# A change to a kernel

A Trainium2 kernel in raw Bass. Each change is traced through the code before it is run; then its result is given, and at the end why.

## The inputs

From the reference program:

~~~python
kernel_name = 'mk_gnn_resnorm_d1_gnn_r8_62d724'
~~~

The reference program's inputs, by name, type and shape:

~~~text
x: float32 [8192, 256]
src: int32 [131072]
dst: int32 [131072]
edge_attr_64: float32 [131072, 64]
L0_gnn_w_e: float32 [64, 256]
L0_gnn_b_e: float32 [256]
L0_gnn_w1: float32 [256, 256]
L0_gnn_b1: float32 [256]
L0_gnn_w2: float32 [256, 256]
L0_gnn_b2: float32 [256]
L0_gnn_bn1_g: float32 [256]
L0_gnn_bn1_b: float32 [256]
L0_gnn_in_w: float32 [768, 256]
L0_gnn_in_b: float32 [768]
L0_gnn_out_w: float32 [256, 256]
L0_gnn_out_b: float32 [256]
L0_gnn_bn2_g: float32 [256]
L0_gnn_bn2_b: float32 [256]
L0_gnn_m_w1: float32 [256, 512]
L0_gnn_m_b1: float32 [512]
L0_gnn_m_w2: float32 [512, 256]
L0_gnn_m_b2: float32 [256]
L0_gnn_bn3_g: float32 [256]
L0_gnn_bn3_b: float32 [256]
~~~

## The kernel

This version passes the check below. Parts that the changes do not touch are left out, as marked.

~~~python
from contextlib import ExitStack
import concourse.bass as bass
from concourse import mybir
fp32 = mybir.dt.float32
f32r = mybir.dt.float32r
i32 = mybir.dt.int32
ALU = mybir.AluOpType
ACT = mybir.ActivationFunctionType
AX = mybir.AxisListType
N, C, E, ED = 8192, 256, 131072, 64
H, NPG = 4, 32
DH = C // H
CC = C // 128
P = 128
TG = 8
GE = TG * P
NG = E // GE
PG = TG // 2
NP = NG * PG
IT = 32
GI = NG // IT
TI = GI * PG // 2
ND = NP // 2
NB = N // IT
NX = 8
NM = 8
NEA = 3
AHEAD = 3
XB = 16
XB_ROWS = N // XB // P
XB_PAIR = XB * PG + 16
SLACK = 1
BN_SCALE = 1.0 / (1.0 + 1e-5) ** 0.5
LN_EPS = 1e-5
PER = N // NG
V_INB, V_B1, V_B2, V_G1, V_A1, V_OB, V_G2, V_A2, V_MB1, V_MB2, V_G3, V_A3 = (
    0, 6, 8, 10, 12, 14, 16, 18, 20, 24, 26, 28)
NV = 30
NODE_TURNS = 13
LAST_START = ND + 3
NODE_START = [TI * (j + 2) - 1 for j in range(IT - 1)] + [LAST_START]
TURNS = LAST_START + NODE_TURNS
EA_PE = XB_PAIR // PG + 1
def nodes_in(turn):
    return [(j, turn - at) for j, at in enumerate(NODE_START) if 0 <= turn - at < NODE_TURNS]
def heads_in(turn):
    return [(i, turn - TI * i + 1) for i in range(IT) if 0 <= turn - TI * i + 1 < 2 * TI]
class Kept:
    pass
def gnn_layer(nc, t, out):
    k = Kept()
    k.t, k.out = t, out
    k.sum_dram = nc.dram_tensor("sum_dram", (N, C), fp32, kind="Internal").ap()
    k.oT_dram = nc.dram_tensor("oT_dram", (IT, P, CC, NB), fp32, kind="Internal").ap()
    k.xb_dram = nc.dram_tensor("xb_dram", (N, C), fp32, kind="Internal").ap()
    with ExitStack() as ctx:
        def sb(name, shape, dt=fp32):
            return ctx.enter_context(nc.sbuf_tensor(name, shape, dt))
        k.bank = [ctx.enter_context(nc.psum_tensor(f"bank{n}", [P, 512], fp32)) for n in range(6)]
        k.EA, k.G = k.bank[0:4], k.bank[4]
        k.both = ctx.enter_context(nc.psum_tensor("both", [P, 1024], fp32))
        k.X = [k.both[:, 0:512], k.bank[5], k.both[:, 512:1024]]
        k.aggT = sb("aggT", [P, CC, N])
        k.ident, k.iota = sb("ident", [P, P]), sb("iota", [P, P])
        k.even, k.eps = sb("even", [P, 1]), sb("eps", [P, 1])
        k.vecT = sb("vecT", [P, NV])
        k.s12 = sb("s12", [P, 8])
        k.c0, k.c3, k.mb1 = sb("c0", [P, CC]), sb("c3", [P, CC]), sb("mb1", [P, 4])
        k.fold = sb("fold", [P, CC])
        k.base_i, k.bad_i = sb("base_i", [P, P], i32), sb("bad_i", [P, 1], i32)
        k.lohi = sb("lohi", [P, 6])
        k.srcs = sb("srcs", [P, NG * TG], i32)
        k.rel = sb("rel", [P, NG, TG])
        k.we = sb("we", [P, C])
        k.be_rows = sb("be_rows", [P, C])
        k.xrow = sb("xrow", [P, 2, XB_ROWS, C])
        k.iwT, k.owT = sb("iwT", [P, CC, 3 * C]), sb("owT", [P, CC, C])
        k.w1, k.w2 = sb("w1", [P, CC, C]), sb("w2", [P, CC, C])
        k.m1, k.m2 = sb("m1", [P, CC, 2 * C]), sb("m2", [P, 4, C])
        k.xg = sb("xg", [P, NX, 2 * C])
        k.ea = sb("ea", [P, NEA, 4 * P])
        k.mh, k.ml = sb("mh", [P, NM, 2 * C], f32r), sb("ml", [P, NM, 2 * C], f32r)
        k.onehot = sb("onehot", [P, 2, TG, P], f32r)
        k.agg = sb("agg", [P, C])
        k.xT = sb("xT", [P, 3, CC, NB])
        k.qT, k.kT = sb("qT", [P, CC, NB]), sb("kT", [P, CC, NB])
        k.vn = sb("vn", [P, 2, C])
        k.dif, k.ex = sb("dif", [P, 2 * H, NPG]), sb("ex", [P, 2 * H, NPG])
        k.prob, k.probT = sb("prob", [P, 2 * H, NPG]), sb("probT", [P, 2 * H, P])
        k.mx, k.sm, k.rs = sb("mx", [P, 2 * H]), sb("sm", [P, 2 * H]), sb("rs", [P, 2 * H])
        k.oT = sb("oT", [P, 2, CC, NB])
        k.h1, k.o, k.z = sb("h1", [P, CC, NB]), sb("o", [P, CC, NB]), sb("z", [P, CC, NB])
        k.h2 = sb("h2", [P, 4, NB])
        k.xn, k.y = sb("xn", [P, 2, 2, C]), sb("y", [P, 1, 2, C])
        k.dst_g = k.h2[:, :, :].rearrange("p c n -> p (c n)").bitcast(i32)
        k.dst_p = k.oT[:, :, :, :].rearrange("p a c (g t) -> p (a c g) t", t=TG).bitcast(i32)
        k.gammas = k.xn[:, :, :, :].rearrange("p a b c -> p (a b) c")[:, 0:3, :]
        k.r = k.y[:, 0, :, :]
        k.stats, k.mv = sb("stats", [P, 2, 6]), sb("mv", [P, 2, 2])
        k.logv, k.root = sb("logv", [P, 2]), sb("root", [P, 2])
        k.rstd, k.fix = sb("rstd", [P, 2]), sb("fix", [P, 2])
        program(nc, k)
def program(nc, k):
    t, EA, G, X = k.t, k.EA, k.G, k.X
    aggT, ident, vecT, s12 = k.aggT, k.ident, k.vecT, k.s12
    xg, ea, mh, ml, onehot = k.xg, k.ea, k.mh, k.ml, k.onehot
    with ExitStack() as ctx:
        def sem(name):
            return ctx.enter_context(nc.semaphore(name))
        s_src, s_src2, s_dstg, s_dstp = (sem(f"s_{n}_loaded") for n in (
            "src", "src_rest", "dst_groups", "dst_tiles"))
        s_we, s_vec, s_in, s_ow, s_w1, s_w2, s_m1, s_m2, s_gam = (
            sem(f"s_{n}_loaded") for n in ("we", "vectors", "in_w", "out_w", "w1", "w2",
                                           "m1", "m2", "gammas"))
        s_ber = sem("s_be_rows_loaded")
        s_xrow = [sem(f"s_x_part_{n}") for n in range(2)]
        s_xadd, s_xbst = sem("s_be_added"), [sem(f"s_xb_stored_{n}") for n in range(2)]
        s_ident, s_set, s_own = sem("s_ident"), sem("s_banks_set"), sem("s_setup_chain")
        s_base, s_baseT = sem("s_base_made"), sem("s_base_spread")
        s_scaled, s_fold, s_c0, s_mc = (sem(n) for n in ("s_weights_scaled", "s_v_bias_folded",
                                                         "s_c0_made", "s_m1_c0"))
        s_bias = sem("s_biases_made")
        s_ea = [sem(f"s_edge_attr_{n}") for n in range(NEA)]
        s_xg = [sem(f"s_gathered_{n}") for n in range(NX)]
        s_seedv = sem("s_x_b_e_seeded")
        s_seed, s_prod, s_mh, s_ml = (sem(n) for n in ("s_x_seeded", "s_ea_product", "s_msg_high",
                                                       "s_msg_low"))
        s_seg, s_agg, s_aggT, s_added = (sem(n) for n in (
            "s_group_summed", "s_agg_copied", "s_agg_transposed", "s_agg_added"))
        s_oh = sem("s_onehot_made")
        s_pre = [sem(f"s_agg_preloaded_{n}") for n in range(2)]
        s_xT = [sem(f"s_xT_loaded_{n}") for n in range(3)]
        s_qc, s_v, s_vc = sem("s_q_k_copied"), sem("s_v"), sem("s_v_copied")
        s_sc, s_dif, s_exp, s_prob, s_soft = (sem(n) for n in (
            "s_scores", "s_scores_shifted", "s_exp", "s_probs", "s_softmax_chain"))
        s_av, s_oc = sem("s_attention_out"), sem("s_attention_out_copied")
        s_ost = [sem(f"s_oT_stored_{n}") for n in range(2)]
# ... lines 138 to 150 left out
        def _(sp):
            def load_ea(n):
                if n >= NEA:
                    sp.wait_ge(s_prod, 2 * (n - NEA) + 2)
                sp.dma_start(ea[:, n % NEA, :], t["ea"][n, :, :]).then_inc(s_ea[n % NEA], 16)
            def load_xT(i):
                if i >= 3:
                    sp.wait_ge(s_o, i - 2)
                    sp.wait_ge(s_v, i - 2)
                sp.dma_start(k.xT[:, i % 3, :, :], t["xT"][i, :, :, :]).then_inc(s_xT[i % 3], 16)
            def preload(i):
                if i >= 2:
                    sp.wait_ge(s_pre[i % 2], 16 * (i // 2))
                sp.dma_start(aggT[:, :, i * NB:(i + 1) * NB],
                             t["xT"][i, :, :, :]).then_inc(s_pre[i % 2], 16)
# ... lines 166 to 176 left out
            def load_part(m):
                if m >= 2:
                    sp.wait_ge(s_xbst[m % 2], 16 * (m // 2))
                sp.dma_start(k.xrow[:, m % 2, :, :], x_parts[m, :, :, :]).then_inc(s_xrow[m % 2], 16)
# ... lines 181 to 214 left out
            def stored():
                for n in range(2):
                    sp.wait_ge(s_out[n], 16 * (IT // 2))
                    sp.wait_ge(s_ost[n], 16 * (IT // 2))
            with sp.If(sp.value_load(k.bad_i[0:1, 0:1], min_val=0, max_val=1) > 0):
                stored()
                sp.sem_inc(s_go, 1)
# ... lines 222 to 224 left out
        def _(pool):
            nc.gpsimd.memset(ident[:, :], 0.0).then_inc(s_ident, 1)
            pool.wait_ge(s_ident, 1)
            nc.gpsimd.affine_select(out=ident[:, :], in_=ident[:, :], compare_op=ALU.not_equal,
                                    fill=1.0, base=0, pattern=[[-1, P]],
                                    channel_multiplier=1).then_inc(s_ident, 1)
            nc.gpsimd.iota(k.iota[:, :], [[1, P]], base=0, channel_multiplier=0,
                           allow_small_or_imprecise_dtypes=True).then_inc(s_ident, 1)
            nc.gpsimd.iota(k.even[:, :], [[1, 1]], base=0, channel_multiplier=PER,
                           allow_small_or_imprecise_dtypes=True).then_inc(s_ident, 1)
            for q in range(NP):
                if q == 0:
                    pool.wait_ge(s_src, 16)
                if q == 8 * PG:
                    pool.wait_ge(s_src2, 16)
                if q == XB_PAIR:
                    for n in range(2):
                        pool.wait_ge(s_xbst[n], 16 * (XB // 2))
                if NX <= q < XB_PAIR + NX:
                    pool.wait_ge(s_seedv, q - NX + 1)
                if q >= XB_PAIR + NX:
                    pool.wait_ge(s_seed, q - NX + 1 - XB_PAIR)
                for n in range(2):
                    at = 2 * q + n
                    pool.indirect_dma_start(
                        xg[:, q % NX, n * C:(n + 1) * C], None,
                        t["x"] if q < XB_PAIR else k.xb_dram[:, :],
                        bass.IndirectOffsetOnAxis(k.srcs[:, at:at + 1], 0)
                    ).then_inc(s_xg[q % NX], 16)
            with pool.If(pool.value_load(k.bad_i[0:1, 0:1], min_val=0, max_val=1) > 0):
                pool.wait_ge(s_go, 1)
                general_pool(nc, k, g, pool)
        @block.scalar
        def _(act):
            nc.scalar.preload_act_table_set("natural_log_exp_and_others")
            act.dma_start(k.be_rows[:, :], t["be_rows"]).then_inc(s_ber, 16)
            act.dma_start(k.we[:, :], t["we"]).then_inc(s_we, 16)
            act.dma_start(vecT[:, :], t["vec"]).then_inc(s_vec, 16)
            act.dma_start(k.iwT[:, :, :], t["in_w"]).then_inc(s_in, 16)
            act.dma_start(k.gammas[:, :, :], t["gammas"]).then_inc(s_gam, 16)
            act.dma_start(k.owT[:, :, :], t["out_w"]).then_inc(s_ow, 16)
            act.dma_start(k.w1[:, :, :], t["w1"]).then_inc(s_w1, 16)
            act.dma_start(k.w2[:, :, :], t["w2"]).then_inc(s_w2, 16)
            act.dma_start(k.m1[:, :, :], t["m1"]).then_inc(s_m1, 16)
            act.dma_start(k.m2[:, :, :], t["m2"]).then_inc(s_m2, 16)
            def seed(q):
                act.wait_ge(s_xg[q % NX], 32 * (q // NX + 1))
                act.wait_ge(s_ml, q - 3)
                nc.scalar.copy(EA[q % 4][:, :], xg[:, q % NX, :]).then_inc(s_seed, 1)
            def high(q):
                act.wait_ge(s_prod, q // 2 + 1)
                nc.scalar.activation(mh[:, q % NM, :], EA[q % 4][:, :], ACT.Relu
                                     ).then_inc(s_mh, 1)
            def copy_agg(n):
                act.wait_ge(s_seg, n + 1)
                nc.scalar.copy(k.agg[:, :], G[:, 0:C]).then_inc(s_agg, 1)
            def biased(to, of, bias, func):
                for c in range(CC):
                    ins = nc.scalar.activation(to[:, c, :], of[:, c * NB:(c + 1) * NB], func,
                                               bias=bias[:, c:c + 1])
                return ins
            def attention(i, step):
# ... lines 287 to 291 left out
                if step == 6:
                    act.wait_ge(s_dif, i + 1)
                    nc.scalar.activation(k.ex[:, :, :], k.dif[:, :, :], ACT.Exp,
                                         scale=DH ** -0.5).then_inc(s_exp, 1)
                if step == 9:
# ... lines 297 to 307 left out
            def node(j, step):
                A, B, L, M, D = (X[1], X[1], X[1], X[2], X[2]) if j < IT - 1 else (
                    EA[0], EA[1], EA[2], EA[0], EA[1])
                if step == 1:
                    if j >= IT - 2:
                        act.wait_ge(s_p1, j + 1)
                    biased(k.h1, A, vecT[:, V_B1:V_B1 + 2], ACT.Relu).then_inc(s_h1, 1)
                if step == 5:
                    act.wait_ge(s_o, j + 1)
                    if j == 0:
                        act.wait_ge(s_bias, 1)
                    if j >= IT - 2:
                        act.wait_ge(s_p4, j)
# ... lines 321 to 327 left out
                        act.wait_ge(s_p3, 2 * j + half + 1)
                    biased(k.h2[:, 2 * half:2 * half + 2, :], (L, M)[half],
                           k.mb1[:, 2 * half:2 * half + 2], ACT.Relu).then_inc(s_h2, 1)
                if step == 11:
                    act.wait_ge(s_mv, j + 1)
                    if j >= IT - 3:
                        act.wait_ge(s_rs, 3 * j)
                    nc.scalar.activation(k.logv[:, :], k.mv[:, :, 1], ACT.Ln, bias=k.eps[:, 0:1]
                                         ).then_inc(s_log, 1)
                    act.wait_ge(s_log, j + 1)
                    nc.scalar.activation(k.root[:, :], k.logv[:, :], ACT.Exp, scale=-0.5
                                         ).then_inc(s_root, 1)
            for turn in range(TURNS):
                a, b = 2 * turn, 2 * turn + 1
                for q in (a + 2, b + 2):
                    if XB_PAIR <= q < NP:
                        seed(q)
                for q in (a, b):
                    if q < NP:
                        high(q)
                if turn % 2 == 1 and 3 <= turn <= 2 * NG + 1:
                    copy_agg(turn // 2 - 1)
                n = turn // 2 + 1
                if turn % 2 == 0 and EA_PE <= n < NG:
                    act.wait_ge(s_ea[n % NEA], 16 * (n // NEA + 1))
                for i, step in heads_in(turn):
                    attention(i, step)
                for j, step in nodes_in(turn):
                    node(j, step)
            with act.If(act.value_load(k.bad_i[0:1, 0:1], min_val=0, max_val=1) > 0):
                act.wait_ge(s_go, 1)
                general_scalar(nc, k, g, act)
        @block.vector
        def _(dve):
            made = [0]
            def step_of(ins):
                ins.then_inc(s_own, 1)
                made[0] += 1
            def settle():
                dve.wait_ge(s_own, made[0])
            def seed(q):
                dve.wait_ge(s_xg[q % NX], 32 * (q // NX + 1))
                if q < 4:
                    dve.wait_ge(s_set, 1)
                else:
                    dve.wait_ge(s_ml, q - 3)
                nc.vector.tensor_tensor(
                    EA[q % 4][:, :].rearrange("p (t c) -> p t c", c=C),
                    k.be_rows[:, :].unsqueeze(1).to_broadcast([P, 2, C]),
                    xg[:, q % NX, :].rearrange("p (t c) -> p t c", c=C), ALU.add
                ).then_inc(s_seedv, 1)
            lo, hi, base, bad, span, off = (k.lohi[:, n:n + 1] for n in range(6))
            dve.wait_ge(s_ident, 4)
            step_of(nc.vector.tensor_copy(G[:, 2 * P:3 * P], k.iota[:, :]))
            nc.vector.memset(k.eps[:, :], LN_EPS)
            step_of(nc.vector.memset(k.probT[:, :, :], 0.0))
            dve.wait_ge(s_ber, 16)
            seed(0)
            seed(1)
            dve.wait_ge(s_dstg, 16)
            nc.vector.tensor_reduce(hi, k.dst_g[:, :], AX.X, ALU.max)
            step_of(nc.vector.tensor_reduce(lo, k.dst_g[:, :], AX.X, ALU.min))
            settle()
            step_of(nc.vector.tensor_scalar(base, lo, float(N - P), None, ALU.min))
            settle()
            nc.vector.tensor_tensor(span, hi, base, ALU.subtract)
            nc.vector.tensor_tensor(bad, lo, k.even[:, :], ALU.subtract)
            step_of(nc.vector.tensor_tensor(off, base, k.even[:, :], ALU.subtract))
            settle()
            nc.vector.tensor_scalar(span, span, float(P - 1), None, ALU.is_gt)
            nc.vector.tensor_scalar(bad, bad, float(-PER * SLACK), None, ALU.is_lt)
            step_of(nc.vector.tensor_scalar(off, off, float(AHEAD * NB - (GI - 1) * PER - P), None,
                                            ALU.is_gt))
            settle()
            step_of(nc.vector.tensor_tensor(bad, bad, span, ALU.max))
            settle()
            nc.vector.tensor_tensor(bad, bad, off, ALU.max).then_inc(s_base, 1)
            dve.wait_ge(s_baseT, 1)
            dve.wait_ge(s_dstp, 16)
            step_of(nc.vector.tensor_tensor(
                k.rel[:, :, :], k.dst_p[:, :, :],
                X[0][:, 0:P].unsqueeze(2).to_broadcast([P, NG, TG]), ALU.subtract))
            nc.vector.tensor_copy(k.base_i[:, :], X[0][:, 0:P])
            step_of(nc.vector.tensor_reduce(span, X[0][:, P:2 * P], AX.X, ALU.max))
            settle()
            nc.vector.tensor_copy(k.bad_i[:, :], span)
            def weights(turn):
                if turn == 1:
                    dve.wait_ge(s_gam, 16)
                    dve.wait_ge(s_ow, 16)
                    dve.wait_ge(s_w2, 16)
                    dve.wait_ge(s_m2, 16)
                    for n, (w, blocks) in enumerate(((k.w2, CC), (k.owT, CC), (k.m2, 4))):
                        ins = nc.vector.scalar_tensor_tensor(
                            w[:, :, :], w[:, :, :], BN_SCALE,
                            k.gammas[:, n:n + 1, :].to_broadcast([P, blocks, C]),
                            ALU.mult, ALU.mult)
                    ins.then_inc(s_scaled, 1)
                    dve.wait_ge(s_vec, 16)
                    for n, v in enumerate((V_G1, V_G2, V_G3)):
                        ins = nc.vector.tensor_scalar(s12[:, 2 * n:2 * n + 2], vecT[:, v:v + 2],
                                                      BN_SCALE, None, ALU.mult)
                    step_of(ins)
                if turn == 2:
                    settle()
                    nc.vector.tensor_tensor(s12[:, 6:8], s12[:, 0:2], s12[:, 2:4], ALU.add)
                    nc.vector.tensor_tensor(k.c0[:, :], s12[:, 0:2], vecT[:, V_B2:V_B2 + 2],
                                            ALU.mult)
                    nc.vector.tensor_tensor(k.fold[:, :], s12[:, 2:4], vecT[:, V_OB:V_OB + 2],
                                            ALU.mult)
                    step_of(nc.vector.tensor_tensor(k.c3[:, :], vecT[:, V_A1:V_A1 + 2],
                                                    vecT[:, V_A2:V_A2 + 2], ALU.add))
                    settle()
                    step_of(nc.vector.tensor_tensor(k.c0[:, :], k.c0[:, :], k.fold[:, :], ALU.add))
                    settle()
                    step_of(nc.vector.tensor_tensor(k.c0[:, :], k.c0[:, :], k.c3[:, :], ALU.add))
                    settle()
                    dve.wait_ge(s_fold, 1)
                    nc.vector.tensor_tensor(k.c0[:, :], k.c0[:, :], X[1][:, 0:2], ALU.add
                                            ).then_inc(s_c0, 1)
                    dve.wait_ge(s_c0, 1)
                    step_of(nc.vector.tensor_tensor(k.c3[:, :], k.c0[:, :],
                                                    vecT[:, V_MB2:V_MB2 + 2], ALU.add))
                    settle()
                    step_of(nc.vector.tensor_tensor(k.c3[:, :], k.c3[:, :], s12[:, 4:6], ALU.mult))
                    settle()
                    nc.vector.tensor_tensor(k.c3[:, :], k.c3[:, :], vecT[:, V_A3:V_A3 + 2],
                                            ALU.add)
                if turn == 3:
                    dve.wait_ge(s_mc, 1)
                    nc.vector.tensor_tensor(k.mb1[:, :], X[1][:, 4:8], vecT[:, V_MB1:V_MB1 + 4],
                                            ALU.add).then_inc(s_bias, 1)
            def low(q):
                dve.wait_ge(s_mh, q + 1)
                nc.vector.scalar_tensor_tensor(ml[:, q % NM, :], EA[q % 4][:, :], 0.0,
                                               mh[:, q % NM, :].bitcast(fp32), ALU.max,
                                               ALU.subtract).then_inc(s_ml, 1)
            def add_be(n):
                dve.wait_ge(s_xrow[n % 2], 16 * (n // 2 + 1))
                part = k.xrow[:, n % 2, :, :]
                nc.vector.tensor_tensor(
                    part, k.be_rows[:, :].unsqueeze(1).to_broadcast([P, XB_ROWS, C]), part, ALU.add).then_inc(s_xadd, 1)
            def make_onehot(n):
                nc.vector.tensor_tensor(
                    onehot[:, n % 2, :, :],
                    G[:, 2 * P:3 * P].unsqueeze(1).to_broadcast([P, TG, P]),
                    k.rel[:, n, :].unsqueeze(2).to_broadcast([P, TG, P]),
                    ALU.is_equal).then_inc(s_oh, 1)
            def add_agg(n):
# ... lines 477 to 487 left out
                nc.vector.tensor_tensor(window,
                                        G[:, 0:C].rearrange("p (c n) -> p c n", n=P),
                                        window, ALU.add).then_inc(s_added, 1)
            def attention(i, step):
                quarter = [slice(n * NPG, (n + 1) * NPG) for n in range(P // NPG)]
# ... lines 493 to 504 left out
                if step == 7:
# ... lines 506 to 511 left out
                    dve.wait_ge(s_soft, 4 * i + 3)
                    nc.vector.tensor_tensor(k.prob[:, :, :], k.ex[:, :, :],
                                            k.rs[:, :].unsqueeze(2).to_broadcast([P, 2 * H, NPG]),
                                            ALU.mult).then_inc(s_soft, 1)
                    dve.wait_ge(s_soft, 4 * i + 4)
                    for g in quarter:
                        ins = nc.vector.transpose(k.probT[g, :, g], k.prob[g, :, :])
                    ins.then_inc(s_prob, 1)
            def node(j, step):
                B, D = (X[1], X[2]) if j < IT - 1 else (EA[1], EA[1])
                if step == 4:
# ... lines 523 to 526 left out
                    for c in range(CC):
                        ins = nc.vector.scalar_tensor_tensor(
                            k.o[:, c, :], k.xT[:, j % 3, c, :], s12[:, 6 + c:7 + c],
                            B[:, c * NB:(c + 1) * NB], ALU.mult, ALU.add)
                    ins.then_inc(s_o, 1)
                if step == 9:
# ... lines 533 to 536 left out
                    nc.vector.tensor_tensor(k.r[:, :, :].rearrange("p b c -> p (b c)"), D[:, :],
                                            k.xn[:, j % 2, :, :].rearrange("p b c -> p (b c)"),
                                            ALU.add).then_inc(s_r, 1)
                if step == 10:
                    dve.wait_ge(s_r, j + 1)
# ... lines 542 to 548 left out
                if step == 11:
                    var = k.mv[:, :, 1]
                    dve.wait_ge(s_root, j + 1)
                    nc.vector.scalar_tensor_tensor(k.fix[:, :], k.root[:, :], -0.5, k.root[:, :],
                                                   ALU.mult, ALU.mult).then_inc(s_rs, 1)
                    dve.wait_ge(s_rs, 3 * j + 1)
                    nc.vector.scalar_tensor_tensor(k.fix[:, :], var, LN_EPS, k.fix[:, :],
                                                   ALU.add, ALU.mult).then_inc(s_rs, 1)
                    dve.wait_ge(s_rs, 3 * j + 2)
                    nc.vector.scalar_tensor_tensor(k.rstd[:, :], k.fix[:, :], 1.5, k.root[:, :],
                                                   ALU.add, ALU.mult).then_inc(s_rs, 1)
                    dve.wait_ge(s_rs, 3 * j + 3)
                    for b in range(2):
                        ins = nc.vector.tensor_scalar(k.y[:, 0, b, :], k.r[:, b, :],
                                                      k.mv[:, b, 0:1], k.rstd[:, b:b + 1],
                                                      ALU.subtract, ALU.mult)
                    ins.then_inc(s_y, 1)
            add_be(0)
            make_onehot(0)
            for turn in range(TURNS):
                a, b = 2 * turn, 2 * turn + 1
                for q in (a + 2, b + 2):
                    if q < XB_PAIR:
                        seed(q)
                n = turn // 2
                if turn % 2 == 0 and n >= 1:
                    if 2 <= n < NG + 2:
                        add_agg(n - 2)
                    if n < XB:
                        add_be(n)
                    if n < NG:
                        make_onehot(n)
                for q in (a, b):
                    if q < NP:
                        low(q)
                if turn < TI:
# ... lines 585 to 587 left out
                for j, step in nodes_in(turn):
                    node(j, step)
            with dve.If(dve.value_load(k.bad_i[0:1, 0:1], min_val=0, max_val=1) > 0):
                dve.wait_ge(s_go, 1)
                general_vector(nc, k, g, dve)
        @block.tensor
        def _(pe):
            def product(to, blocks, stationary, moving, start=True, stop=True):
                for c in range(blocks):
                    ins = nc.tensor.matmul(to, stationary(c), moving(c),
                                           start=start and c == 0, stop=stop and c == blocks - 1)
                return ins
            pe.wait_ge(s_ident, 2)
            for b in EA:
                for n in range(4):
                    ins = nc.tensor.matmul(b[:, n * P:(n + 1) * P], ident[:, :], ident[:, :],
                                           start=n == 0, stop=n == 3, skip_group_check=True)
            ins.then_inc(s_set, 1)
            pe.wait_ge(s_base, 1)
            nc.tensor.transpose(X[0][:, 0:P], k.lohi[:, 2:3].to_broadcast([P, P]), ident[:, :])
            nc.tensor.transpose(X[0][:, P:2 * P], k.lohi[:, 3:4].to_broadcast([P, P]), ident[:, :]
                                ).then_inc(s_baseT, 1)
            pe.wait_ge(s_we, 16)
            def products(d):
                n, h = d // 2, d % 2
                if h == 0 and n < EA_PE:
                    pe.wait_ge(s_ea[n % NEA], 16 * (n // NEA + 1))
                if 2 * d < XB_PAIR:
                    pe.wait_ge(s_seedv, 2 * d + 2)
                else:
                    pe.wait_ge(s_seed, 2 * d + 2 - XB_PAIR)
                for two in range(2):
                    for pair in range(2):
                        rows = slice(pair * ED, (pair + 1) * ED)
                        at = (2 * h + two) * P
                        ins = nc.tensor.matmul(EA[(2 * d + pair) % 4][:, two * C:(two + 1) * C],
                                               ea[rows, n % NEA, at:at + P], k.we[rows, :],
                                               start=False, stop=True,
                                               skip_group_check=True)
                ins.then_inc(s_prod, 1)
            def sum_group(n):
                if n == NG - 1:
                    pe.wait_ge(s_ml, NP)
                    pe.wait_ge(s_added, n)
                else:
                    pe.wait_ge(s_oh, n + 2)
                for tile in range(TG):
                    q, two = PG * n + tile // 2, tile % 2
                    for half in (mh, ml):
                        ins = nc.tensor.matmul(G[:, 0:C], onehot[:, n % 2, tile, :],
                                               half[:, q % NM, two * C:(two + 1) * C],
                                               start=tile == 0 and half is mh,
                                               stop=tile == TG - 1 and half is ml)
                ins.then_inc(s_seg, 1)
            def transpose_agg(n):
                pe.wait_ge(s_agg, n + 1)
                for c in range(CC):
                    ins = nc.tensor.transpose(G[:, c * P:(c + 1) * P],
                                              k.agg[:, c * P:(c + 1) * P], ident[:, :])
                ins.then_inc(s_aggT, 1)
            def weights(turn):
                if turn == 2:
                    pe.wait_ge(s_scaled, 1)
                    pe.wait_ge(s_vec, 16)
                    for b in range(CC):
                        ins = product(X[1][:, b:b + 1], CC,
                                      lambda c: k.owT[:, c, b * P:(b + 1) * P],
                                      lambda c: vecT[:, V_INB + 4 + c:V_INB + 5 + c])
                    ins.then_inc(s_fold, 1)
                if turn == 3:
                    pe.wait_ge(s_c0, 1)
                    pe.wait_ge(s_m1, 16)
                    for b in range(4):
                        ins = product(X[1][:, 4 + b:5 + b], CC,
                                      lambda c: k.m1[:, c, b * P:(b + 1) * P],
                                      lambda c: k.c0[:, c:c + 1])
                    ins.then_inc(s_mc, 1)
            def attention(i, step):
                xT = k.xT[:, i % 3, :, :]
                if step in (2, 3):
                    if step == 2:
                        pe.wait_ge(s_xT[i % 3], 16 * (i // 3 + 1))
                    if step == 3 and i >= 3:
                        pe.wait_ge(s_r, i - 2)
                    for n, b in ((1, 0),) if step == 2 else ((1, 1), (0, 0), (0, 1)):
                        if i == 0 and step == 2:
                            pe.wait_ge(s_in, 16)
                        if i >= 1 and step == 2:
                            pe.wait_ge(s_vc, i)
                        o = n * C + b * P
                        product((X[2], X[0])[n][:, b * NB:(b + 1) * NB], CC,
                                lambda c: k.iwT[:, c, o:o + P], lambda c: xT[:, c, :])
                if step == 5:
                    pe.wait_ge(s_qc, i + 1)
                    for b in range(2):
                        row = slice(b * P, (b + 1) * P)
                        for h in range(H):
                            at, c = DH * (h % 2), h // 2
                            col = (2 * b + c) * P
                            ins = nc.tensor.matmul(X[2 * (h % 2)][:, col:col + P],
                                                   k.qT[at:at + DH, c, row], k.kT[at:at + DH, c, row],
                                                   start=True, stop=True)
                    ins.then_inc(s_sc, 1)
                if step in (7, 8):
# ... lines 692 to 699 left out
                if step == 10:
# ... lines 701 to 705 left out
                    for b in range(2):
                        for h in range(H):
                            at, col = DH * (h % 2), h // 2 * NB + b * P
                            ins = nc.tensor.matmul(X[1][at:at + DH, col:col + P],
                                                   k.vn[:, b, h * DH:(h + 1) * DH],
                                                   k.probT[:, H * (h % 2) + 2 * b + h // 2, :],
                                                   start=True, stop=True)
                    ins.then_inc(s_av, 1)
            def node(j, step):
                A, B, L, M, D = (X[1], X[1], X[1], X[2], X[2]) if j < IT - 1 else (
                    EA[0], EA[1], EA[2], EA[0], EA[1])
                if step == 0:
                    if j == 0:
# ... lines 719 to 727 left out
                if step == 4:
# ... lines 729 to 731 left out
                    for b in range(CC):
                        to = B[:, b * NB:(b + 1) * NB]
                        product(to, CC, lambda c: k.owT[:, c, b * P:(b + 1) * P],
                                lambda c: k.oT[:, j % 2, c, :], stop=False)
                        ins = product(to, CC, lambda c: k.w2[:, c, b * P:(b + 1) * P],
                                      lambda c: k.h1[:, c, :], start=False)
# ... lines 738 to 779 left out
class General:
    TILES, BLOCKS = E // P, N // P
# ... lines 782 to 797 left out
    def buffers(k):
        b = Kept()
        rows = k.xg
        b.rows_x, b.rows_s, b.msg = rows[:, 0, 0:C], rows[:, 0, C:2 * C], rows[:, 1, 0:C]
        b.block_rows, b.we = rows[:, 1, C:2 * C], rows[:, 2, 0:C]
        b.same, b.same_low = rows[:, 2, C:C + P], rows[:, 2, C + P:C + 2 * P]
        b.below, b.feat, b.featT = rows[:, 3, 0:P], rows[:, 3, P:P + ED], rows[:, 3, 2 * P:3 * P]
        b.dst_f, b.to_f, b.earlier = (rows[:, 4, n:n + 1] for n in range(3))
        b.src_i, b.dst_i, b.to_i = (k.dst_g[:, n:n + 1] for n in range(3))
        return b
def general_sync(nc, k, g, sp):
# ... lines 809 to 814 left out
    sp.dma_start(b.we[0:ED, :], t["we"][0:ED, :]).then_inc(g.we, 16)
    sp.dma_start(b.we[ED:ED + 1, :], t["be_rows"][0:1, :]).then_inc(g.we, 16)
    with sp.Fori(0, g.TILES) as n:
        sp.wait_ge(g.free, n + 1)
# ... lines 819 to 839 left out
    sp.wait_ge(g.out, 16 * IT + 16)
def general_pool(nc, k, g, pool):
    b, t = General.buffers(k), k.t
    nc.gpsimd.memset(b.below, 1.0).then_inc(g.below, 1)
    pool.wait_ge(g.below, 1)
    nc.gpsimd.affine_select(out=b.below, in_=b.below, compare_op=ALU.is_gt, fill=0.0, base=0,
                            pattern=[[-1, P]], channel_multiplier=1).then_inc(g.below, 1)
    pool.wait_ge(g.init, 64)
    pool.sem_inc(g.free, 1)
    with pool.Fori(0, g.TILES) as n:
        pool.wait_ge(g.load, 48 * n + 48)
        pool.sem_inc(g.turn, 1)
        pool.indirect_dma_start(b.rows_x, None, t["x"],
                                bass.IndirectOffsetOnAxis(b.src_i, 0)).then_inc(g.x, 16)
        pool.indirect_dma_start(b.rows_s, None, k.sum_dram[:, :],
                                bass.IndirectOffsetOnAxis(b.dst_i, 0)).then_inc(g.rows, 16)
        pool.wait_ge(g.new, n + 1)
        pool.sem_inc(g.turn, 1)
        pool.indirect_dma_start(k.sum_dram[:, :], bass.IndirectOffsetOnAxis(b.to_i, 0),
                                b.rows_s, None, bounds_check=N - 1,
                                oob_is_err=False).then_inc(g.store, 16)
        pool.wait_ge(g.store, 16 * n + 16)
        pool.sem_inc(g.free, 1)
def general_scalar(nc, k, g, act):
    b, X = General.buffers(k), k.X
# ... lines 865 to 888 left out
def general_vector(nc, k, g, dve):
    b, X, bank = General.buffers(k), k.X, k.bank
# ... lines 891 to 894 left out
    with dve.Fori(0, g.TILES) as n:
# ... lines 896 to 902 left out
        dve.wait_ge(g.chain, 4 * n + 1)
        nc.vector.tensor_tensor(b.same_low, b.same, b.below, ALU.mult).then_inc(g.chain, 1)
        dve.wait_ge(g.chain, 4 * n + 2)
        nc.vector.tensor_reduce(b.earlier, b.same_low, AX.X, ALU.max).then_inc(g.chain, 1)
# ... lines 907 to 912 left out
        dve.wait_ge(g.x, 16 * n + 16)
        nc.vector.tensor_tensor(b.msg, bank[2][:, 0:C], b.rows_x, ALU.add).then_inc(g.msg, 1)
        dve.wait_ge(g.msg, 2 * n + 1)
        nc.vector.tensor_scalar(b.msg, b.msg, 0.0, None, ALU.max).then_inc(g.msg, 1)
        dve.wait_ge(g.sum, n + 1)
        dve.wait_ge(g.rows, 16 * n + 16)
        nc.vector.tensor_tensor(b.rows_s, bank[3][:, 0:C], b.rows_s, ALU.add).then_inc(g.new, 1)
    dve.sem_inc(g.placed, 1)
    with dve.Fori(0, g.BLOCKS) as n:
# ... lines 922 to 926 left out
    with dve.Fori(0, IT) as j:
# ... lines 928 to 950 left out
        nc.vector.scalar_tensor_tensor(k.fix[:, :], k.root[:, :], -0.5, k.root[:, :], ALU.mult,
                                       ALU.mult).then_inc(g.norm, 1)
        dve.wait_ge(g.norm, 6 * j + 4)
        nc.vector.scalar_tensor_tensor(k.fix[:, :], var, LN_EPS, k.fix[:, :], ALU.add, ALU.mult
                                       ).then_inc(g.norm, 1)
        dve.wait_ge(g.norm, 6 * j + 5)
        nc.vector.scalar_tensor_tensor(k.rstd[:, :], k.fix[:, :], 1.5, k.root[:, :], ALU.add,
                                       ALU.mult).then_inc(g.norm, 1)
        dve.wait_ge(g.norm, 6 * j + 6)
        for n in range(2):
# ... lines 961 to 963 left out
def general_tensor(nc, k, g, pe):
    b, X, bank, ident = General.buffers(k), k.X, k.bank, k.ident
    pe.wait_ge(g.we, 32)
    pe.wait_ge(g.wl, 2)
    with pe.Fori(0, g.TILES) as n:
        pe.wait_ge(g.dst, n + 1)
        nc.tensor.transpose(bank[1][:, 0:P], b.dst_f.to_broadcast([P, P]), ident[:, :])
        nc.tensor.transpose(bank[0][0:ED, 0:P], b.feat, ident[:, :]).then_inc(g.T, 1)
        pe.wait_ge(g.featT, n + 1)
        nc.tensor.matmul(bank[2][:, 0:C], b.featT, b.we, start=True, stop=True
                         ).then_inc(g.prod, 1)
        pe.wait_ge(g.msg, 2 * n + 2)
        nc.tensor.matmul(bank[3][:, 0:C], b.same, b.msg, start=True, stop=True).then_inc(g.sum, 1)
    with pe.Fori(0, g.BLOCKS) as n:
        pe.wait_ge(g.block, 16 * n + 16)
# ... lines 979 to 982 left out
        ins.then_inc(g.blockT, 1)
    def product(to, blocks, stationary, moving, start=True, stop=True):
        for c in range(blocks):
            ins = nc.tensor.matmul(to, stationary(c), moving(c), start=start and c == 0,
                                   stop=stop and c == blocks - 1)
        return ins
# ... lines 989 to 1023 left out
def kernel(**inputs):
# ... lines 1025 to 1028 left out
    def w(name):
        return np.asarray(inputs["L0_gnn_" + name])
    def by_row(a):
        return a.reshape(-1, P, a.shape[-1]).transpose(1, 0, 2)
# ... lines 1033 to 1052 left out
    for name, a in laid.items():
        a = np.ascontiguousarray(a)
        arrays[f"in_{name}_dram"] = a
        t[name] = nc.dram_tensor(f"in_{name}_dram", a.shape, _mybir.dt.from_np(a.dtype),
                                 kind="ExternalInput").ap()
    out = nc.dram_tensor("out_0_dram", (N, C), fp32, kind="ExternalOutput").ap()
# ... lines 1059 to 1062 left out
~~~

## The check

Each version is built for the chip and then run in the instruction-level simulator with its race detector on. The run must end, and the outputs must be finite and agree with the reference within bounds. A version can fail by a data race, a semaphore race, a deadlock, NaN or inf, wrong values, a read of memory that it has not written, or a refusal by the build. The simulator fills memory that was never written with NaN and refuses most reads of bytes that still belong to an earlier tile.

## Change 1, to the kernel above

~~~diff
--- before.py
+++ after.py
@@ -72,7 +72,8 @@
         k.srcs = sb("srcs", [P, NG * TG], i32)
         k.rel = sb("rel", [P, NG, TG])
         k.we = sb("we", [P, C])
-        k.be_rows = sb("be_rows", [P, C])
+        k.be_rows, k.be_hl = sb("be_rows", [P, C]), sb("be_hl", [P, C], f32r)
+        k.be_ones = sb("be_ones", [P, P], f32r)
         k.xrow = sb("xrow", [P, 2, XB_ROWS, C])
         k.iwT, k.owT = sb("iwT", [P, CC, 3 * C]), sb("owT", [P, CC, C])
         k.w1, k.w2 = sb("w1", [P, CC, C]), sb("w2", [P, CC, C])
@@ -85,8 +86,8 @@
         k.xT = sb("xT", [P, 3, CC, NB])
         k.qT, k.kT = sb("qT", [P, CC, NB]), sb("kT", [P, CC, NB])
         k.vn = sb("vn", [P, 2, C])
-        k.dif, k.ex = sb("dif", [P, 2 * H, NPG]), sb("ex", [P, 2 * H, NPG])
-        k.prob, k.probT = sb("prob", [P, 2 * H, NPG]), sb("probT", [P, 2 * H, P])
+        k.dif, k.probT = sb("dif", [P, 2 * H, NPG]), sb("probT", [P, 2 * H, P])
+        k.ex = k.prob = k.dif
         k.mx, k.sm, k.rs = sb("mx", [P, 2 * H]), sb("sm", [P, 2 * H]), sb("rs", [P, 2 * H])
         k.oT = sb("oT", [P, 2, CC, NB])
         k.h1, k.o, k.z = sb("h1", [P, CC, NB]), sb("o", [P, CC, NB]), sb("z", [P, CC, NB])
@@ -122,7 +123,7 @@
         s_bias = sem("s_biases_made")
         s_ea = [sem(f"s_edge_attr_{n}") for n in range(NEA)]
         s_xg = [sem(f"s_gathered_{n}") for n in range(NX)]
-        s_seedv = sem("s_x_b_e_seeded")
+        s_be = sem("s_be_split")
         s_seed, s_prod, s_mh, s_ml = (sem(n) for n in ("s_x_seeded", "s_ea_product", "s_msg_high",
                                                        "s_msg_low"))
         s_seg, s_agg, s_aggT, s_added = (sem(n) for n in (
@@ -240,10 +241,8 @@
                 if q == XB_PAIR:
                     for n in range(2):
                         pool.wait_ge(s_xbst[n], 16 * (XB // 2))
-                if NX <= q < XB_PAIR + NX:
-                    pool.wait_ge(s_seedv, q - NX + 1)
-                if q >= XB_PAIR + NX:
-                    pool.wait_ge(s_seed, q - NX + 1 - XB_PAIR)
+                if q >= NX:
+                    pool.wait_ge(s_seed, q - NX + 1)
                 for n in range(2):
                     at = 2 * q + n
                     pool.indirect_dma_start(
@@ -269,7 +268,10 @@
             act.dma_start(k.m2[:, :, :], t["m2"]).then_inc(s_m2, 16)
             def seed(q):
                 act.wait_ge(s_xg[q % NX], 32 * (q // NX + 1))
-                act.wait_ge(s_ml, q - 3)
+                if q < 4:
+                    act.wait_ge(s_set, 1)
+                else:
+                    act.wait_ge(s_ml, q - 3)
                 nc.scalar.copy(EA[q % 4][:, :], xg[:, q % NX, :]).then_inc(s_seed, 1)
             def high(q):
                 act.wait_ge(s_prod, q // 2 + 1)
@@ -337,10 +339,12 @@
                     act.wait_ge(s_log, j + 1)
                     nc.scalar.activation(k.root[:, :], k.logv[:, :], ACT.Exp, scale=-0.5
                                          ).then_inc(s_root, 1)
+            seed(0)
+            seed(1)
             for turn in range(TURNS):
                 a, b = 2 * turn, 2 * turn + 1
                 for q in (a + 2, b + 2):
-                    if XB_PAIR <= q < NP:
+                    if q < NP:
                         seed(q)
                 for q in (a, b):
                     if q < NP:
@@ -365,25 +369,22 @@
                 made[0] += 1
             def settle():
                 dve.wait_ge(s_own, made[0])
-            def seed(q):
-                dve.wait_ge(s_xg[q % NX], 32 * (q // NX + 1))
-                if q < 4:
-                    dve.wait_ge(s_set, 1)
-                else:
-                    dve.wait_ge(s_ml, q - 3)
-                nc.vector.tensor_tensor(
-                    EA[q % 4][:, :].rearrange("p (t c) -> p t c", c=C),
-                    k.be_rows[:, :].unsqueeze(1).to_broadcast([P, 2, C]),
-                    xg[:, q % NX, :].rearrange("p (t c) -> p t c", c=C), ALU.add
-                ).then_inc(s_seedv, 1)
             lo, hi, base, bad, span, off = (k.lohi[:, n:n + 1] for n in range(6))
             dve.wait_ge(s_ident, 4)
             step_of(nc.vector.tensor_copy(G[:, 2 * P:3 * P], k.iota[:, :]))
+            nc.vector.tensor_scalar(k.be_ones[:, :], ident[:, :], 0.0, None, ALU.mult)
             nc.vector.memset(k.eps[:, :], LN_EPS)
             step_of(nc.vector.memset(k.probT[:, :, :], 0.0))
             dve.wait_ge(s_ber, 16)
-            seed(0)
-            seed(1)
+            step_of(nc.vector.tensor_scalar(k.be_hl[:, :], k.be_rows[:, :], 0.0, None, ALU.mult))
+            settle()
+            for row in (0, 32):
+                nc.vector.tensor_scalar(k.be_ones[row:row + 1, :], ident[row:row + 1, :], 0.0, 1.0,
+                                        ALU.mult, ALU.add)
+            step_of(nc.vector.tensor_copy(k.be_hl[0:1, :], k.be_rows[0:1, :]))
+            settle()
+            nc.vector.tensor_tensor(k.be_hl[32:33, :], k.be_rows[0:1, :],
+                                    k.be_hl[0:1, :].bitcast(fp32), ALU.subtract).then_inc(s_be, 1)
             dve.wait_ge(s_dstg, 16)
             nc.vector.tensor_reduce(hi, k.dst_g[:, :], AX.X, ALU.max)
             step_of(nc.vector.tensor_reduce(lo, k.dst_g[:, :], AX.X, ALU.min))
@@ -567,9 +568,6 @@
             make_onehot(0)
             for turn in range(TURNS):
                 a, b = 2 * turn, 2 * turn + 1
-                for q in (a + 2, b + 2):
-                    if q < XB_PAIR:
-                        seed(q)
                 n = turn // 2
                 if turn % 2 == 0 and n >= 1:
                     if 2 <= n < NG + 2:
@@ -607,15 +605,19 @@
             nc.tensor.transpose(X[0][:, 0:P], k.lohi[:, 2:3].to_broadcast([P, P]), ident[:, :])
             nc.tensor.transpose(X[0][:, P:2 * P], k.lohi[:, 3:4].to_broadcast([P, P]), ident[:, :]
                                 ).then_inc(s_baseT, 1)
+            pe.wait_ge(s_be, 1)
             pe.wait_ge(s_we, 16)
             def products(d):
                 n, h = d // 2, d % 2
                 if h == 0 and n < EA_PE:
                     pe.wait_ge(s_ea[n % NEA], 16 * (n // NEA + 1))
+                pe.wait_ge(s_seed, 2 * d + 2)
                 if 2 * d < XB_PAIR:
-                    pe.wait_ge(s_seedv, 2 * d + 2)
-                else:
-                    pe.wait_ge(s_seed, 2 * d + 2 - XB_PAIR)
+                    for tile in range(4):
+                        nc.tensor.matmul(
+                            EA[(2 * d + tile // 2) % 4][:, tile % 2 * C:(tile % 2 + 1) * C],
+                            k.be_ones[:, :], k.be_hl[:, :], start=False, stop=True,
+                            skip_group_check=True)
                 for two in range(2):
                     for pair in range(2):
                         rows = slice(pair * ED, (pair + 1) * ED)
~~~

### Trace

1. The diff, in order.
- SBUF: adds `be_hl` [P, C] and `be_ones` [P, P], both f32r.
- SBUF: drops `ex` and `prob` and makes both names for `dif`.
- Semaphores: `s_seedv` goes, `s_be` comes.
- Pool: one gather guard, `s_seed >= q-NX+1`, for every `q >= NX`.
- ACT: `seed` covers all q, with `s_set` for q < 4. `seed(0)` and `seed(1)` precede the loop.
- DVE: the seed function and its calls go; the code that builds `be_ones` and `be_hl` comes.
- PE: waits on `s_be`. `products(d)` waits `s_seed >= 2d+2`, and for 2d < XB_PAIR adds four f32r matmuls into banks EA[2d%4] and EA[(2d+1)%4].

2. Constants: NG = 128, PG = 4, NP = 512, NB = 256, XB_ROWS = 4, TI = 8, XB_PAIR = 80, EA_PE = 21.

3. Space, bytes per partition before the change. aggT 65536, ident and iota 1024, small vectors 200, base_i/bad_i/lohi 540, srcs and rel 8192, we and be_rows 2048, xrow 8192, iwT 6144, owT 2048, w1/w2 4096, m1/m2 8192: 106212. xg 16384, ea 6144, mh/ml 32768, onehot 8192, agg 1024: 170724. xT 6144, qT/kT 4096, vn 2048, dif/ex/prob 3072, probT 4096, mx/sm/rs 96: 190276. oT 4096, h1/o/z 6144, h2 4096, xn 4096, y 2048, statistics 96: 210852. The change adds 1024 + 512 and removes 2048, giving 210340. The Trainium skill's SBUF page puts usable space near 208 KiB = 212992. The sum shrinks by 512, so space is no issue.

4. First writes of the new buffers. `be_ones` = ident * 0 runs after `dve.wait_ge(s_ident, 4)`, so ident is complete. It carries no increment, but the later probT memset and the `be_hl` zeroing do. `settle()` waits for 3, after the G copy (1), memset (2) and zeroing (3). DVE is a FIFO queue, so `be_ones` is complete there. The zeroing of `be_hl` reads `be_rows` after `s_ber >= 16`. All 128 partitions of both buffers are written, so the K=128 matmul reads no unwritten byte.

5. Row writes. `be_ones[0:1]` and `[32:33]` become 0*ident + 1 = 1. `be_hl[0:1]` is the f32r copy, own count 4, settled. Then `be_hl[32:33]` = be_rows[0] - high, with `s_be`. Is the read of `be_hl[0:1]` stale? The skill's Vector page warns that the DRAIN does not order such a read; `settle()` between them closes it. Both inputs start at partition 0, the same quadrant, and the output starts at 32, a quadrant boundary. `.bitcast(fp32)` on the read matches the form used in `low`. The `s_be` increment follows the `be_ones` row writes on the same queue, so PE's `s_be >= 1` covers both buffers.

6. Value of the bias matmul: out[m, c] = sum over k of ones[k, m]*be_hl[k, c] = high[c] + low[c], with all other rows zero. Both operands are f32r and every write to them is through an f32r output. The split leaves a residual far below fp32 message error. Width 256 fp32 fits half a bank. Tiles 0 and 1 fill both halves of bank 2d%4, tiles 2 and 3 both halves of the next. Each half gets the bias exactly once.

7. Accumulate or overwrite? `start=False` adds only where has_written is set. The setup loop writes four blocks per EA bank, the first with start, so all 512 columns end set before `s_set`. ACT writes do not change the bits, and no start matmul touches EA in the printed lines before the last node's use. The bias therefore adds to the ACT-written seed, as the ea product already did.

8. Which edges get the bias? `2 * d < XB_PAIR` is d < 40, that is q 0..79. Pool takes `t["x"]` for q < 80 and `xb_dram` from q = 80, so 79 gets the matmul and 80 the stored sum. No pair is doubled or missed.

9. Count of `s_seed`. ACT seeds 0 and 1, then 2t+2 and 2t+3 at turn t, so the last is 511 at turn 254. Each increments once in order, and seed q gives q+1. `products(0)` needs 2, `products(40)` needs 82, `products(255)` needs 512: all supplied. The Pool guard at q = 8 needs 1 (seed 0 read slot 0), at q = 88 it needs 81 (seed 80), and at 511 it needs 504 (seed 503). Slot reuse is exact, and the next gather's increment on that `s_xg` comes only after its wait has passed.

10. EA bank hazards. seed(4) waits `s_ml >= 1`, so low(0) has read bank 0. high(0) is earlier on ACT and waited for `s_prod`, so PE is finished with it. seed(82) waits 79, meaning low(78), which read the same bank 2. For q < 4 the setup matmuls are behind `s_set`. PE writes the pair only after both seeds. No two engines share a bank unordered.

11. Can the move to ACT make a cycle? ACT turn t seeds 2t+2, needing low(2t-2), and 2t+3, needing low(2t-1). Both are in DVE turn t-1, placed before its attention and node work. At start, seed(0) needs gathers and `s_set`, both independent of DVE. PE then needs `s_base` and `s_be`, which need only ident, dst and be_rows loads; the ACT queue issues the be_rows load before any seed wait. At turn 1, seeds 4 and 5 need lows 0 and 1, which need highs 0 and 1 of ACT turn 0, which need `s_prod` 1. At turn 2, DVE blocks for `s_fold` in `weights`, but after low(4) and low(5); ACT seeds 6 and 7 need only low(3). From turn 39 the pattern is that of the earlier ACT seeding. The PE turn loop is left out; no printed line closes a cycle.

12. Pool at q = 80 waits for both `s_xbst` at 128. add_be(15) comes at DVE turn 30, while seeds up to 79 need no later gather. No cycle.

13. Waits that left with the DVE seed: `s_xg`, `s_set` and `s_ml` on DVE. Later DVE reads have their own: `low` has `s_mh`, `add_be` has `s_xrow` and the earlier `s_ber`. `sum_group(n)` relies on `s_oh >= n+2`; onehot n+1 is issued at turn 2n+2, after low(4n+3), which does not involve seeds. Group 0 needs onehot(1) at turn 2, after low(3). The `s_ea` wait on ACT at turn 2n-2 precedes seed(4n) at turn 2n-1, so PE still gets it through `s_seed` for n >= 21.

14. Aliasing of `dif`, `ex`, `prob`. The Exp is elementwise in place after `s_dif >= i+1`. The multiply is in place behind `s_soft >= 4i+3`, and the transposes read behind `s_soft >= 4i+4`. fp32 `tensor_tensor` has no 2-port mode, so equal in/out ranges are safe. Does the next head overwrite too soon? Head i+1 runs 8 turns later, and ACT's Exp for i+1 waits for the `s_dif` of that head's DVE write to `dif`. The attention lines that write `dif` and sum `ex` are partly left out. With one read set per head, no printed reader needs the shifted scores after the Exp.

15. Row tiles. The bias matmuls use all 128 rows; the following ea matmuls use rows 0-63 on bank 2d%4 and 64-127 on the next. The full-height matmul overlaps both row groups, so two disjoint row tiles never meet in one bank because of the new lines.

16. Weighing: no fault was found. The riskiest new access is the ACT copy into EA[q%4] for the early pairs, closed by `act.wait_ge(s_set, 1)` and `act.wait_ge(s_ml, q - 3)`. Next is the shared `dif`, closed by the `s_dif`/`s_soft` chain. The residual doubt is in the left-out attention lines. The forecast is a pass.

Verdict before the run: it passes the check (chance of passing: 87 in 100).

### Result

The version failed with a data race.

~~~text
PsumBankConflict: PSUM bank conflict (core 0): PE WRITE(both) and the earlier DVE READ(both) both use PSUM bank 6, partitions 0-31, and nothing orders them: the earlier instruction is DVE instruction #23 and engine PE is only synchronized with DVE instructions through #20.
Prior Instruction I-8188 : DVE TensorReduce out=[dt.float32@lohi_set+4:[[6, 128], [1, 1]]] in=[dt.float32@both_set+128:[[1024, 128], [1, 128]]] op=AluOpType.max axis=AxisListType.X  update:S[s_setup_chain]++1
Current Instruction I-12884 :  PE Matmult wait:S[s_in_w_loaded]>=16 out=[dt.float32@both_set:[[1024, 128], [1, 256]]] in=[dt.float32@xT_set:[[1536, 128], [1, 256]], dt.float32@iwT_set+256:[[1536, 128], [1, 128]]] start_tensor_calc=True stop_tensor_calc=False tile_size=(128, 128) tile_position=(0, 0) 
~~~

## Trying a fix

The message names PE's first matmul of head 0, step 2, writing `X[0]` in bank 6, and DVE #23, the setup `tensor_reduce` of `X[0][:, P:2 * P]` into `span`. PE knows DVE only through #20, the increment of `s_base`; instructions #21 and #22 also read this bank. Before the change, PE's `s_seedv >= 4` depended on DVE seeds 2 and 3 in its turn 0, after these setup reads. The new `pe.wait_ge(s_seed, 2 * d + 2)` is met for early pairs by ACT seeds that need only gathers and `s_set`; the `s_be` increment is before the reads. The head's `s_in` covers weights only. A repair must order PE's first head write after those reads. `s_oh >= 1` does so: `make_onehot(0)` follows the whole setup on DVE. Waiting before `products(0)` would hold back more work than necessary. Later `X[1]` setup writes have `s_scaled` and `s_c0`.

~~~diff
--- before.py
+++ after.py
@@ -674,4 +674,5 @@
                     for n, b in ((1, 0),) if step == 2 else ((1, 1), (0, 0), (0, 1)):
                         if i == 0 and step == 2:
+                            pe.wait_ge(s_oh, 1)
                             pe.wait_ge(s_in, 16)
                         if i >= 1 and step == 2:
~~~

DVE completes its three `X[0]` reads before `make_onehot(0)` supplies `s_oh` 1, so the new wait covers them. That increment needs `s_baseT`, already issued by PE, and the input loads, but no head work, so no cycle appears. No space or count changes. The remaining risk is another order once supplied by `s_seedv`, or a reader of the shared `dif` in left-out attention lines; later heads have the handshakes checked in the code, so a pass is likelier. Chance of passing: 80 in 100.

The patched version passed the check.

The patched version passed, so `s_oh >= 1` closes the reported race; it was not run on a chip. It is a cure and keeps the change whole. PE's first head product now also waits for `add_be(0)` and its `s_xrow` load, and for `make_onehot(0)`. A wait for `s_own >= 11`, which the `span` reduce reaches, would drop those. "later heads have the handshakes checked in the code" partly rests on left-out attention lines.

## Why change 1 failed

The deciding rule is the PSUM page's in the Trainium skill: two engines that use one bank and quadrant must be ordered, whatever columns they touch. Before the change, DVE queue order behind PE's `s_seedv` wait protected these reads. Only the wait for 4, in `products(1)`, covers them: seeds 0 and 1 precede the reads. That `products(1)` comes before head 0's step 2 on PE rests on the left-out turn loop; the pass of the first version agrees with it. The page says a chip raises `PSUM_COLLISION` and colliding reads return wrong data. PE could also overwrite the bases before `rel` reads them.

The trace in hindsight. Step 13 failed. It listed "Waits that left with the DVE seed: `s_xg`, `s_set` and `s_ml` on DVE", and then checked DVE's own later reads, the `s_oh` wait of `sum_group` and the `s_ea` wait that reaches PE through ACT. It never asked what else PE's removed `s_seedv` wait had ordered.

Step 10's "No two engines share a bank unordered" examined EA alone, and step 16 concluded "no fault was found". Step 16 also placed "The residual doubt" in the left-out attention lines, while the racing read and write are both printed. Step 11 traced the startup for cycles only.

The printed code showed the hole. `heads_in` gives head 0 step 2 at turn 1. `(X[2], X[0])[n]` with n = 1 writes `X[0]`, and DVE's preamble reads `X[0]` after `dve.wait_ge(s_baseT, 1)`.

Step 3's SBUF total, step 9's seed counts and step 8's boundary at pair 80 recount correctly.

To carry over. When a handoff moves from one engine to another, list every earlier access by the old engine that the consumer's removed wait also covered, including startup reads of PSUM banks reused later, and find a remaining order for each one that the consumer's later work conflicts with.
